# A change to a kernel

A Trainium2 kernel in raw Bass. Each change is traced through the code before it is run; then its result is given, and at the end why.

## The inputs

The reference program's inputs, by name, type and shape:

~~~text
L0_attn_inputs: float32 [4, 1024, 256]
L0_attn_attn_mask: bool [256, 256]
L0_attn_Wq: float32 [256, 256]
L0_attn_bq: float32 [256]
L0_attn_Wk: float32 [256, 256]
L0_attn_bk: float32 [256]
L0_attn_Wv: float32 [256, 256]
L0_attn_bv: float32 [256]
L0_attn_Wo: float32 [256, 256]
L0_attn_bo: float32 [256]
L0_attn_ln1_g: float32 [256]
L0_attn_ln1_b: float32 [256]
L0_attn_W1: float32 [256, 1024]
L0_attn_b1: float32 [1024]
L0_attn_W2: float32 [1024, 256]
L0_attn_b2: float32 [256]
L0_attn_ln2_g: float32 [256]
L0_attn_ln2_b: float32 [256]
L0_ffn_router_w: float32 [8, 256]
L0_ffn_expert_fc: float32 [8, 256, 1024]
L0_ffn_expert_proj: float32 [8, 256, 1024]
~~~

## The kernel

This version passes the check below. Parts that the changes do not touch are left out, as marked.

~~~python
from contextlib import ExitStack
import concourse.bass as bass
from concourse import mybir
ALU = mybir.AluOpType
ACT = mybir.ActivationFunctionType
F32 = mybir.dt.float32
I32 = mybir.dt.int32
AX_X, AX_XY = mybir.AxisListType.X, mybir.AxisListType.XY
P = 128
B, L, D = 4, 1024, 256
TOK = B * L
H, DH = 16, 16
F = 1024
E, HD = 8, 1024
EPS_FLOW, EPS_LN = 1e-6, 1e-5
KT = D // P
T = 512
NC = T // P
G = TOK // T
GPB = L // T
GPG = G // 2
NT = TOK // P
FT = F // P
HPT = P // DH
# ... lines 25 to 29 left out
UPT = P // UNIT
# ... lines 31 to 37 left out
MIXED_TILES = (11, 14, 17, 20, 23, 26, 29, 31, 33)
assert EARLY % 3 == 0 and len(MIXED_TILES) == MIXED and MIXED_TILES[-1] == SLOTS - 1
RING = 6
ROWS = 6
FULL_TILES = [j for j in range(SLOTS) if j not in MIXED_TILES]
UP_BUFFER = [n % 3 if n < EARLY else (n - EARLY) % 2 for n in range(FULL)]
def of_units(j):
    return j in MIXED_TILES
def mixed_of(j):
    return MIXED_TILES.index(j)
def full_of(j):
    return FULL_TILES.index(j)
def rows_in(j):
    return sum(16 * (UPT if of_units(n) else 1) for n in range(j % ROWS, j + 1, ROWS))
# ... lines 52 to 58 stand in the diff
    def wait(self, eng, g, k):
        value = g * self.per + k
        if not isinstance(value, int) or value > 0:
            eng.wait_ge(self.sem, value)
    def wait_if_any(self, eng, g, k):
        if 0 <= g < G:
            self.wait(eng, g, k)
EVENTS = {
# ... lines 67 to 73 stand in the diff
    "n1t": 2, "n1tc": 2, "w1": FT, "gelu": FT, "w2": FT, "r2": NC, "bs2": NC, "ba2": NC, "ve2": NC, "rs2": NC,
    "g2": NC, "r3": NC, "bs3": NC, "ba3": NC, "ve3": NC, "rs3": NC, "mr3": NC, "xr": NC,
    "xrt": NC, "xrtc": NC, "lgt": 1, "lgc": 1, "lgm": 1, "choose": 7, "count": 1, "place": 3, "acc": 1, "slot": 1,
}
PE_FIRST = [
    ("a_proj", 0, 0), ("a_proj", 0, 1), ("a_proj", 0, 2), ("a_proj", 0, 3), ("a_proj", 0, 4), ("a_proj", 0, 5),
    ("a_dots1", 0, 0), ("a_proj", 1, 0), ("a_share1", 0, 0), ("a_proj", 1, 1), ("a_proj", 1, 2), ("a_proj", 1, 3),
    ("a_proj", 1, 4), ("e_proj", 2, 0), ("a_dots2", 0, 0), ("a_proj", 1, 5), ("a_comp", 0, 0), ("e_proj", 2, 1),
    ("e_proj", 2, 2), ("p_share2", 0, 0), ("e_proj", 2, 3), ("p_pairs", 0, 0), ("p_kt", 0, 0), ("t_shift", 0, 0),
    ("p_mix", 0, 0), ("p_out", 0, 0), ("a_dots1", 1, 0), ("p_pairs", 0, 1), ("p_kt", 0, 1), ("p_mix", 0, 1),
    ("p_out", 0, 1), ("a_share1", 1, 0), ("p_kt", 0, 2), ("h_turn", 0, 0), ("h_turn", 0, 1), ("h_up", 0, 0),
    ("p_pairs", 0, 2), ("h_up", 0, 1), ("h_down", 0, 0), ("h_up", 0, 2), ("h_down", 0, 1), ("h_up", 0, 3),
    ("h_down", 0, 2), ("p_mix", 0, 2), ("a_dots2", 1, 0), ("h_down", 0, 3), ("p_out", 0, 2), ("h_up", 0, 4),
# ... lines 87 to 190 left out
def all_groups(first, order, last, steps):
    for name, g, i in first:
        steps[name](g, g % 2, i)
    for n in range(2, LAST_PERIODS):
        for name, i in order:
            g = n - LAG[name[0]]
            if 0 <= g < G:
# ... lines 198 to 200 left out
def build(nc, x_d, xT_d, wqkvo_d, bq_d, bk_d, bv_d, bo_d, g1_d, be1_d, w1_d, b1_d, w2_d, b2_d, g2_d, be2_d,
          g1c_d, be1c_d, rw_d, fc_d, pj_d, out_d):
    ctx = ExitStack()
    with ctx:
# ... lines 205 to 210 left out
        before = sb("before", [P, P])
# ... lines 212 to 234 left out
        def s1(name, shape, dt=F32):
            return sb(name, shape, dt, groups)
# ... lines 237 to 262 left out
        def s1(name, shape, dt=F32):
            return sb(name, shape, dt, part1)
# ... lines 265 to 267 left out
        head_of = s1("head_of", [P, HPT])
        head_at = s1("head_at", [P, NC, 4 * HPT])
        of_head = s1("of_head", [P, P])
        any_chunk, earlier = s1("any_chunk", [P, P]), s1("earlier", [P, P])
# ... lines 272 to 277 left out
        cc = s1("cc", [P, 2, KT, T])
        carry1, carry2 = s1("carry1", [P, 2 * KT]), s1("carry2", [P, 2 * KT])
        num, den = s1("num", [P, P]), s1("den", [P, P])
        recip, comp = s1("recip", [P, P]), s1("comp", [P, P])
        cons = s1("cons", [P, P])
        spread = s1("spread", [P, NC, P])
        total_ex = s1("total_ex", [P, L // T])
        empty = s1("empty", [P, ROW])
        in_block = s1("in_block", [P, 4])
        residue, chunk_of = s1("residue", [P, HPT]), s1("chunk_of", [P, NC])
        spare_room = s1("spare_room", [P, EARLY_ROOM])
        kT = s1("kT", [P, 2, KT, T])
        qs = s1("qs", [P, KT, T])
        vpad = s1("vpad", [P, 2, NC, H // 2, 4 * DH])
# ... lines 292 to 299 stand in the diff
        down_room = s1("down_room", [P, DOWN_ROOM])
        g1, be1 = s1("g1s", [P, D]), s1("be1s", [P, D])
# ... lines 302 to 308 stand in the diff
        def s2(name, shape, dt=F32):
            return sb(name, shape, dt, part2)
        xs = s2("xs", [P, ROWS, ROW])
        token = s2("token", [P, 3], I32)
        xsT = s2("xsT", [P, KT, P])
        relu = s2("relu", [P, 2, 512])
        act_own = [s2("act0", [P, FE, P]), s2("act1", [P, FE, P])]
        res, y = s2("res", [P, 3, D]), s2("y", [P, 3, D])
        mst, mmv = s2("mst", [P, 3, 6]), s2("mmv", [P, 3, 2])
        mvare, mrstd = s2("mvare", [P, 3, 1]), s2("mrstd", [P, 3, 1])
        fc = s2("fc", [P, 3, KT, HD])
        pj = s2("pj", [P, E, FE, D])
        down_units.append(s2("down_unit3", [P, FE, D]))
        part2.close()
        up_units.append(xrow[:].rearrange("p a c r -> p (a c r)")[:, 0:KT * HD].rearrange("p (k n) -> p k n", k=KT))
        up_units.append(fc[:, 2])
        actT = [act_own[0][:], act_own[1][:], hT[:].rearrange("p a (f t) -> p (a f) t", t=P)]
        bank = [ctx.enter_context(nc.psum_tensor(f"bank{n}", [P, 512], F32)) for n in range(8)]
        pa, ps0, ps1, pm, pc, pb, po0, po1 = bank
        SUMS, CARRY = 0, 128
        LOGITS = D
        EARLIER = LOGITS + NC * 32
        TOTAL = EARLIER + NC * E
        WITH_TOTAL = (NC + 1) * E
        BANK4 = [ps0, ps1, pa, pc]
        VALUE2 = [ps0, ps1]
        AHEAD4, AHEAD2 = [po0, po1, pm, po0], [po1, pm]
        def project_to(g):
            return (AHEAD4, AHEAD2) if g == 1 else (BANK4, VALUE2)
        def q_of(g, m):
            if g == 1:
                return r2[:, 2 * m:2 * m + 2].rearrange("p c d -> p (c d)")
            if g == 2:
                return (t2, r3)[m][:].rearrange("p c d -> p (c d)")
            return qT[:, m]
        def k_of(g, m):
# ... lines 345 to 347 left out
        HALF, REST = slice(0, T // 2), slice(T // 2, T)
        xs_d = nc.dram_tensor("routed_rows", [(E * NT + 1) * P, ROW], F32, kind="Internal").ap()
        ev = {name: Event(sem(name), per) for name, per in EVENTS.items()}
        S = {name: ev[name].sem for name in ev}
# ... lines 352 to 357 left out
        carry_tables_made = sem("carry_tables_made")
# ... lines 359 to 376 left out
        def apart(eng):
            eng.sem_inc(apart_sem, 1)
        def chunk(c):
            return slice(c * P, (c + 1) * P)
# ... lines 381 to 383 left out
        def diag(half, c):
            return vpad[:, half, c].rearrange("p j (e k) -> p j e k", k=DH)[:, :, 0:4:3, :]
        @block.sync
        def _(sp):
# ... lines 388 to 390 left out
            def load_rows_of(tile, src, done):
                sp.dma_start(tile[:], src.rearrange("(a n) -> a n", a=1).broadcast_to([P, D])).then_inc(done, 16)
# ... lines 393 to 421 left out
            def empty_tiles(g):
                for e in range(E):
                    at = e * NT + g * NC
                    sp.dma_start(tiles_d[:, at:at + NC, :], empty[:].unsqueeze(1).broadcast_to([P, NC, ROW]))\
                        .then_inc(gone[g // GPG], 16)
            sp.wait_ge(cleared, 1)
            sp.dma_start(tiles_d[:, E * NT:E * NT + 1, :], empty[:].unsqueeze(1).broadcast_to([P, 1, ROW]))\
                .then_inc(spare_in, 16)
            load_xT(2, 0)
            for g in range(G):
                empty_tiles(g)
            for g in range(2, G):
                if g + 1 < G:
# ... lines 435 to 438 left out
            def of_tile(table, j, most):
                at = table[0:1, j:j + 1] if isinstance(j, int) else table[0:1, bass.ds(j, 1)]
                return sp.value_load(at, min_val=0, max_val=most)
# ... lines 442 to 468 left out
            ev["kp"].wait(sp, G - 1, KT)
# ... lines 470 to 480 left out
            ev["wo"].wait(sp, G - 1, NC)
            ev["st"].wait(sp, G - 1, NC)
# ... lines 483 to 515 left out
        def _(pe):
            wq, wk, wv = (wqkv[:, n] for n in range(3))
            wo = wo_s[:]
            def project(g, half, n):
# ... lines 520 to 526 left out
                if n < 4:
# ... lines 528 to 535 left out
                    for k in range(KT):
# ... lines 537 to 539 left out
                        last = nc.tensor.matmul(four[n][:], w[:, k, chunk(m)], xT[:, half, k, :],
                                                start=(k == 0), stop=(k == KT - 1))
                else:
# ... lines 543 to 546 left out
                    for c in range(2):
                        for k in range(KT):
                            last = nc.tensor.matmul(two[n - 4][:, c * D:c * D + D],
                                                    xT[:, half, k, chunk(2 * (n - 4) + c)],
                                                    wv[:, k, :], start=(k == 0), stop=(k == KT - 1))
                last.then_inc(S["proj"], 5 if g == 2 and n == 4 else 1)
            def project_ahead(g, half, n):
# ... lines 554 to 558 left out
                for k in range(KT):
                    last = nc.tensor.matmul((po0, pb)[n % 2][:], (wk, wq)[n // 2][:, k, chunk(n % 2)], xT[:, half, k, :],
                                            start=(k == 0), stop=(k == KT - 1))
                last.then_inc(S["ahead"], 1)
            def dots(g, ready, done):
                ev[ready].wait(pe, g, 2)
                for c in range(NC):
                    for n in range(4):
                        last = nc.tensor.matmul(pc[32 * n:32 * n + 32, SUMS:SUMS + P], head_at[:, c, :],
                                                cc[:, n // 2, n % 2, chunk(c)], start=(c == 0), stop=(c == NC - 1),
                                                skip_group_check=True)
                last.then_inc(S[done], 1)
            def shares(done):
                for n in range(4):
                    rows = slice(32 * n, 32 * n + 32)
                    nc.tensor.matmul(BANK4[n][:], of_head[rows, :], spread[rows].rearrange("p c t -> p (c t)"),
                                     start=True, stop=True).then_inc(S[done], 1)
            def dots1(g, half, _):
                if g == 0:
                    pe.wait_ge(masks_done, HEAD_MASKS)
                ev["sm"].wait(pe, g - 1, 4)
                dots(g, "dot1", "hs1")
            def shifts(g, half, _):
                pe.wait_ge(w1_in, 16 * 4)
                ev["sig"].wait(pe, 2, 4)
                for f in range(FT):
                    for k in range(KT):
                        last = nc.tensor.matmul(pb[:, f:f + 1], w1[:, k, chunk(f)], be1c[:, k:k + 1], start=(k == 0),
                                                stop=(k == KT - 1), skip_group_check=True)
                last.then_inc(shifts_up, 1)
            def share1(g, half, _):
# ... lines 590 to 596 stand in the diff
                ev["v"].wait(pe, g, 4)
                shares("bc1")
            def dots2(g, half, _):
                ev["sm"].wait(pe, g - 1, 4 * 3)
                dots(g, "dot2", "hs2")
            def comp_carry(g, half, _):
                if g == 0:
                    pe.wait_ge(carry_tables_made, 1)
                    pe.wait_ge(masks_done, ALL_MASKS)
                ev["exps"].wait(pe, g, 2)
                ev["cons"].wait(pe, g, 1)
                ev["sm"].wait(pe, g - 1, 4 * NC)
                last = nc.tensor.matmul(pc[:, CARRY:CARRY + 1], earlier[:], total_ex[:, half:half + 1],
                                        start=True, stop=(half == 0))
                if half == 1:
                    last = nc.tensor.matmul(pc[:, CARRY:CARRY + 1], any_chunk[:], total_ex[:, 0:1],
                                            start=False, stop=True)
# ... lines 614 to 620 stand in the diff
                ev["csum"].wait(pe, g, 1)
                shares("bc3")
            def pairs(g, half, c):
                if c == 0:
                    ev["kp"].wait(pe, g, 2)
                    for par in range(2):
                        ev[f"qm{par}"].wait(pe, g, KT)
                    ev["sig"].wait_if_any(pe, g + 1, 4)
                    ev["v"].wait_if_any(pe, g + 1, 4)
                elif c == 1:
                    ev["rden"].wait_if_any(pe, g + 1, 1)
                elif c == 2:
# ... lines 633 to 639 stand in the diff
                    for i in range(4):
                        rows = slice(32 * i, 32 * i + 32)
                        last = nc.tensor.matmul(BANK4[i][:, m * 2 * P:(m + 1) * 2 * P], kT[rows, half, m, chunk(c)],
                                                qm[rows, :, m, chunk(c)], start=True, stop=True,
                                                skip_group_check=True)
                        if m == KT - 1:
                            last.then_inc(S["s"], 1)
            def turn_k(g, half, c):
                ev["xatc"].wait(pe, g, c)
                if c == 0:
                    ev["acc"].wait_if_any(pe, g - 3, 1)
                    ev["lgc"].wait_if_any(pe, g - 3, 1)
                else:
                    ev["xrtc"].wait_if_any(pe, g - 2, c)
                for m in range(KT):
                    last = nc.tensor.transpose(pm[:, chunk(m)], kT[:, half, m, chunk(c)], ident[:])
                last.then_inc(S["kt"], 1)
            def mix(g, half, c):
                fresh = half == 0 and c == 0
                if g == 0 and c == 0:
                    pe.wait_ge(tables_in, 16 * 9)
                ev["ktc"].wait(pe, g, c + 1)
                if not fresh:
# ... lines 663 to 672 stand in the diff
                        if m == 0:
                            ev["sm"].wait(pe, g, 4 * c + j + 1)
                        for e in range(2):
                            last = nc.tensor.matmul(
                                pm[32 * j:32 * j + 32, chunk(m)], vpad[:, half, c, 4 * m + j, 32 * e:32 * e + 32],
                                sm[:, j, 2 * m + e, :],
                                start=(fresh and m == 0 and e == 0), stop=False, skip_group_check=True)
                last.then_inc(S["av"], 1)
                for m in range(KT):
                    for j in range(HPT // 2):
                        at = m * P + 32 * j
                        last = nc.tensor.matmul(ps0[32 * j:32 * j + 32, 32 * m:32 * m + 32],
                                                ktok[:, c % 2, at:at + 32], diag(half, c)[:, 4 * m + j], start=True,
                                                stop=True, skip_group_check=True)
                last.then_inc(S["upd"], 1)
            def attn_out(g, half, c):
                ev["xatc"].wait(pe, g, c + 1)
                ev["sm"].wait(pe, g, 4 * c + 3)
                for m in range(KT):
                    last = nc.tensor.matmul(pa[:, 0:D], xat[:, c % 2, m, :], wo[:, m, :],
                                            start=(m == 0), stop=(m == KT - 1))
                last.then_inc(S["wo"], 1)
            def half_turn(g, half, m):
                ev["n1"].wait(pe, g, NC // 2)
                if m == 0:
                    if g == 0:
                        pe.wait_ge(w1_scaled, KT + 1)
                    ev["gelu"].wait(pe, g - 1, FT)
                else:
                    ev["half_tc"].wait(pe, g, 1)
                for c in range(NC // 2):
                    last = nc.tensor.transpose(pb[:, chunk(c)], n1[:, half, c, chunk(m)], ident[:])
                last.then_inc(S["half_t"], 1)
            def half_up(g, half, f):
# ... lines 707 to 710 left out
                for k in range(KT):
                    last = nc.tensor.matmul(pb[:, HALF], w1[:, k, chunk(f)], n1T[:, k, HALF], start=(k == 0),
                                            stop=(k == KT - 1), skip_group_check=True)
                last.then_inc(S["half_w1"], 1)
            def half_down(g, half, f):
# ... lines 716 to 721 left out
                for c in range(NC // 2):
                    last = nc.tensor.matmul(po0[:, c * D:c * D + D], hT[:, f % 2, chunk(c)], w2[:, f, :],
                                            start=(f == 0 and c == 0), stop=(f == FT - 1), skip_group_check=True)
                last.then_inc(S["half_w2"], 1)
            def turn(g, half, m):
# ... lines 727 to 731 left out
                for c in range(NC // 2, NC):
                    last = nc.tensor.transpose(pb[:, chunk(c)], n1[:, half, c, chunk(m)], ident[:])
                last.then_inc(S["n1t"], 1)
            def up_ffn(g, half, f):
# ... lines 736 to 739 left out
                for k in range(KT):
                    last = nc.tensor.matmul(pb[:, REST], w1[:, k, chunk(f)], n1T[:, k, REST],
                                            start=(k == 0), stop=(k == KT - 1), skip_group_check=True)
                last.then_inc(S["w1"], 1)
            def down_ffn(g, half, f):
# ... lines 745 to 749 left out
                for c in range(NC // 2, NC):
                    last = nc.tensor.matmul((po0, po1)[c // 2][:, (c % 2) * D:(c % 2) * D + D],
                                            hT[:, f % 2, chunk(c)], w2[:, f, :],
                                            start=(f == 0 and c % 2 == 0), stop=(f == FT - 1),
                                            skip_group_check=True)
                last.then_inc(S["w2"], 1)
            def route(g, half, c):
                ev["xr"].wait(pe, g, c + 1)
                ev["xatc"].wait_if_any(pe, g + 2, c + 1)
                if g + 2 >= G and c == 0:
# ... lines 760 to 763 left out
                for m in range(KT):
                    last = nc.tensor.transpose(pm[:, chunk(m)], xrow[:, half, c, chunk(m)], ident[:])
                last.then_inc(S["xrt"], 1)
            def logit(g, half, _):
                ev["xrtc"].wait(pe, g, NC)
                for m in range(KT):
                    for c in range(NC):
                        last = nc.tensor.matmul(pm[32 * c:32 * c + 32, 0:P], rw[:, m, :], xrT[:, c, m, :],
                                                start=(m == 0), stop=(m == KT - 1), skip_group_check=True)
                last.then_inc(S["lgt"], 1)
            def logit_back(g, half, _):
                ev["lgc"].wait(pe, g, 1)
                nc.tensor.transpose(pm[:, LOGITS:LOGITS + P], lgT[:], ident[:]).then_inc(S["lgm"], 1)
            def count(g, half, _):
                ev["choose"].wait(pe, g, 7)
                nc.tensor.matmul(pm[:, EARLIER:EARLIER + WITH_TOTAL], before[:],
                                 onehot[:, 1:NC + 2].rearrange("p c e -> p (c e)"), start=True, stop=False,
                                 skip_group_check=True)
                nc.tensor.matmul(pm[:, EARLIER + E:EARLIER + WITH_TOTAL], ones[:],
                                 running[:].rearrange("p c e -> p (c e)"), start=False, stop=True,
                                 skip_group_check=True).then_inc(S["count"], 1)
            h_bank, x_bank, o_bank, again = (ps0, ps1), pa, pc, (po0, po1)
# ... lines 786 to 792 stand in the diff
                for m in range(KT):
                    last = nc.tensor.transpose(x_bank[:, chunk(m)], xs[:, j % ROWS, chunk(m)], ident[:])
                last.then_inc(M["turned"].sem, 1)
            def free_hidden(j, n):
                if of_units(j - 1):
                    M["square"].wait(pe, mixed_of(j - 1), n + 1)
                else:
                    M["act"].wait(pe, j - 1, n + 1)
            def up(j):
                own = full_of(j)
                at = UP_BUFFER[own]
                pe.wait_ge(fc_in[at], 16 * UP_BUFFER[:own + 1].count(at))
                M["xsT"].wait(pe, j, 1)
                for n in range(2):
                    free_hidden(j, n)
                    for f in range(4):
                        for k in range(KT):
                            last = nc.tensor.matmul(h_bank[n][:, chunk(f)], fc[:, at, k, chunk(4 * n + f)],
                                                    xsT[:, k, :], start=(k == 0), stop=(k == KT - 1))
                    last.then_inc(M["up"].sem, 1)
            def unit(u):
                return slice(u * UNIT, (u + 1) * UNIT)
            def up_mixed(j):
# ... lines 816 to 818 left out
                for n in range(2):
                    free_hidden(j, n)
                    for k in range(KT):
                        for u in range(UPT):
                            last = nc.tensor.matmul(h_bank[n][unit(u), :], xsT[:, k, unit(u)],
                                                    up_units[(UPT * i + u) % RING][:, k, n * 512:n * 512 + 512],
                                                    start=(k == 0), stop=(k == KT - 1), skip_group_check=True)
                    last.then_inc(M["up"].sem, 1)
            def turn_hidden(j):
                if mixed_of(j) > 0:
                    M["act"].wait(pe, MIXED_TILES[mixed_of(j) - 1], 2)
                for n in range(2):
                    M["square"].wait(pe, mixed_of(j), n + 1)
                    for f in range(4):
                        last = nc.tensor.transpose(again[n][:, chunk(f)], relu[:, n, chunk(f)], ident[:])
                    last.then_inc(M["again"].sem, 1)
            def down(j, to=o_bank):
                own = pe.value_load(expert[0:1, full_of(j):full_of(j) + 1], min_val=0, max_val=E - 1)
                M["act"].wait(pe, j, 2)
                M["res"].wait(pe, j - 1, 1)
                for f in range(FE):
                    rows = pj[:, bass.ds(own, 1), f, :].rearrange("p a n -> p (a n)")
                    last = nc.tensor.matmul(to[:, 0:D], actT[j % 3][:, f, :], rows,
                                            start=(f == 0), stop=(f == FE - 1))
                last.then_inc(M["down"].sem, 1)
            def down_mixed(j, to):
# ... lines 845 to 849 left out
                for f in range(FE):
                    for u in range(UPT):
                        last = nc.tensor.matmul(to[unit(u), 0:D], actT[j % 3][:, f, unit(u)], down_units[u][:, f, :],
                                                start=(f == 0), stop=(f == FE - 1), skip_group_check=True)
# ... lines 854 to 881 left out
            down_mixed(SLOTS - 1, pm)
        @block.scalar
        def _(act):
# ... lines 885 to 917 left out
            def split_q(g, half, _):
                for m in range(KT):
                    ev["qp"].wait(act, g, m + 1)
                    ev["s"].wait(act, g - 1, 4 * NC)
                    nc.scalar.activation(qm[:, 0, m], qs[:, m], ACT.Copy, scale=parity[:, 0:1])\
                        .then_inc(S["qm0"], 1)
                    if g == 0 and m == KT - 1:
                        nc.scalar.activation(qm[:, 1, m], qs[:, m], ACT.Copy, scale=parity[:, 1:2])\
                            .then_inc(S["qm1"], 1)
            def take_k(g, half, c):
                ev["kt"].wait(act, g, c + 1)
                ev["upd"].wait(act, g, c - 1)
                nc.scalar.activation(ktok[:, c % 2, :], pm[:, 0:D], ACT.Copy).then_inc(S["ktc"], 1)
            def take_x(g, half, c):
                ev["av"].wait(act, g, c + 1)
                ev["wo"].wait(act, g, c - 1)
                nc.scalar.activation(two_flat(xat, c % 2), pm[:, 0:D], ACT.Copy).then_inc(S["xatc"], 1)
# ... lines 935 to 968 left out
            def turned_row(g, half, c):
                ev["xrt"].wait(act, g, c + 1)
                ev["lgt"].wait(act, g - 1, 1)
                nc.scalar.activation(xrT[:, c].rearrange("p a b -> p (a b)"), pm[:, 0:D], ACT.Copy)\
                    .then_inc(S["xrtc"], 1)
            def turned_logits(g, half, _):
                ev["lgt"].wait(act, g, 1)
                ev["lgm"].wait(act, g - 1, 1)
                nc.scalar.activation(lgT[:], pm[:, 0:P], ACT.Copy).then_inc(S["lgc"], 1)
# ... lines 978 to 982 left out
            def hidden(j):
                for n, src in enumerate((ps0, ps1)):
# ... lines 985 to 990 left out
            def take_down(i, u):
# ... lines 992 to 996 left out
                own = act.value_load(unit_expert[0:1, UPT * i + u:UPT * i + u + 1], min_val=0, max_val=E - 1)
                nc.scalar.activation(down_units[u][:], pj[:, bass.ds(own, 1)].rearrange("p a f n -> p (a f) n"), ACT.Copy)\
# ... lines 999 to 1030 left out
        def _(pool):
            made = [0]
            def make(ins):
                made[0] += 1
                ins.then_inc(masks, 1)
                pool.wait_ge(masks, made[0])
# ... lines 1037 to 1041 left out
            make(nc.gpsimd.memset(row_is[:], 0.0))
            keep_where(row_is[:], ALU.not_equal, 0, [[-1, P]], fill=1.0)
            whole = sm[:].rearrange("p a b t -> p (a b t)").bitcast(I32)[:, 0:L]
            make(nc.gpsimd.iota(whole, [[1, L]], base=1, channel_multiplier=0))
            make(nc.gpsimd.tensor_copy(count_up[:], whole))
            pool.sem_inc(masks_done, 1)
            for tile, inner in ((head_of, 1), (same_head, DH)):
                view = tile[:].rearrange("p (h d) -> p h d", d=inner)
                make(nc.gpsimd.memset(tile[:], 1.0))
                keep_where(view, ALU.is_ge, 0, [[-DH, HPT], [0, inner]])
                make(nc.gpsimd.affine_select(out=view, in_=view, compare_op=ALU.is_ge, fill=0.0, base=DH - 1,
                                             pattern=[[DH, HPT], [0, inner]], channel_multiplier=-1))
            make(nc.gpsimd.memset(head_at[:], 0.0))
            for c in range(NC):
                make(nc.gpsimd.tensor_copy(head_at[:, c, c * HPT:(c + 1) * HPT], head_of[:]))
# ... lines 1057 to 1060 left out
            make(nc.gpsimd.memset(below[:], 1.0))
            make(nc.gpsimd.affine_select(out=below[:].rearrange("p (a h) -> p a h", h=HPT),
                                         in_=below[:].rearrange("p (a h) -> p a h", h=HPT), compare_op=ALU.is_gt,
                                         fill=0.0, base=0, pattern=[[HPT, P // HPT], [0, HPT]],
                                         channel_multiplier=-1))
            pool.sem_inc(masks_done, 1)
            make(nc.gpsimd.memset(vpad[:], 0.0))
            pool.sem_inc(masks_done, 1)
# ... lines 1069 to 1077 left out
            for e in range(4, HPT, 2):
# ... lines 1079 to 1089 left out
            pool.sem_inc(masks_done, 1)
# ... lines 1091 to 1095 left out
            pool.sem_inc(cleared, 1)
            pool.wait_ge(tables_in, 16 * 9)
            make(nc.gpsimd.tensor_tensor(be1[:], be1[:], b2[:], ALU.add))
            def add_bo(g, half, _):
# ... lines 1100 to 1103 left out
                nc.gpsimd.tensor_tensor(xb[:], x[:, g % XBUF], bo[:].unsqueeze(1).broadcast_to([P, NC, D]), ALU.add)\
                    .then_inc(S["xb"], 1)
            def add_be2(g, half, _):
                ev["xb"].wait(pool, g, 1)
                nc.gpsimd.tensor_tensor(x[:, g % XBUF], x[:, g % XBUF], be2[:].unsqueeze(1).broadcast_to([P, NC, D]),
                                        ALU.add).then_inc(S["xe"], 1)
            def rsqrt(g, n, c):
                ev[f"ve{n + 1}"].wait(pool, g, c + 1)
                nc.gpsimd.tensor_tensor(rstd[:, n, c], vare[:, n, c], minus_half[:], ALU.pow)\
                    .then_inc(S[f"rs{n + 1}"], 1)
            def mean_times(g, n, c):
                ev[f"rs{n + 1}"].wait(pool, g, c + 1)
                apart(pool)
                nc.gpsimd.tensor_scalar(mean_rstd[:, n, c], mv[:, n, c, 0:1], rstd[:, n, c], -1.0, ALU.mult, ALU.mult)\
                    .then_inc(S[f"mr{n + 1}"], 1)
            def root1(g, half, c):
                rsqrt(g, 0, c)
                mean_times(g, 0, c)
            def scaled_h(g, half, c):
# ... lines 1123 to 1129 stand in the diff
            def root2(g, half, c):
                rsqrt(g, 1, c)
            def root3(g, half, c):
                rsqrt(g, 2, c)
                mean_times(g, 2, c)
            def split_q(g, half, _):
                for m in range(KT - 1 if g == 0 else KT):
                    ev["qp"].wait(pool, g, m + 1)
                    ev["s"].wait(pool, g - 1, 4 * NC)
                    apart(pool)
                    nc.gpsimd.tensor_scalar(qm[:, 1, m], qs[:, m], parity[:, 1:2], None, ALU.mult)\
                        .then_inc(S["qm1"], 1)
            def scatter(g, half, _):
# ... lines 1143 to 1164 left out
            def take_down(i, u):
                if i > 0:
                    M["down"].wait(pool, MIXED_TILES[i - 1], 1)
                own = pool.value_load(unit_expert[0:1, UPT * i + u:UPT * i + u + 1], min_val=0, max_val=E - 1)
                nc.gpsimd.tensor_copy(down_units[u][:], pj[:, bass.ds(own, 1)].rearrange("p a f n -> p (a f) n"))\
# ... lines 1170 to 1184 left out
        def _(dve):
            made = [0]
            def make(ins):
                made[0] += 1
                ins.then_inc(vector_ready, 1)
                dve.wait_ge(vector_ready, made[0])
            def places(a):
                make(nc.vector.tensor_tensor(normal_at[:, a],
                                             count_up[:, a * T:a * T + T].rearrange("p (c t) -> p c t", c=NC),
                                             chunk_of[:].unsqueeze(2).broadcast_to([P, NC, P]), ALU.mult))
            def counts(a):
                make(nc.vector.tensor_reduce(rnormal[:, a], normal_at[:, a].rearrange("p c t -> p t c"), AX_X, ALU.add))
                make(nc.vector.reciprocal(rnormal[:, a], rnormal[:, a]))
            def weights(a):
                make(nc.vector.tensor_copy(weight_at[0:64, a], chunk_of[0:64].unsqueeze(2).broadcast_to([64, NC, P])))
                make(nc.vector.tensor_copy(weight_at[64:P, a], normal_at[64:P, a]))
            dve.wait_ge(masks_done, COUNTING)
            make(nc.vector.tensor_reduce(residue[:], row_is[:].rearrange("p (a h) -> p h a", h=HPT), AX_X, ALU.add))
            make(nc.vector.tensor_reduce(chunk_of[:], row_is[:].rearrange("p (j c h) -> p c j h", c=NC, h=HPT), AX_XY,
                                         ALU.add))
            make(nc.vector.tensor_copy(of_head[:].rearrange("p (h d) -> p h d", d=DH),
                                       residue[:].unsqueeze(2).broadcast_to([P, HPT, DH])))
            places(0)
            assert made[0] == TABLES1
            counts(0)
            weights(0)
            def carry_tables(g, half, _):
                dve.wait_ge(masks_done, HEAD_MASKS)
                for n in range(4):
                    make(nc.vector.tensor_tensor(any_chunk[:, 32 * n:32 * n + 32].rearrange("p (c h) -> p c h", c=NC),
# ... lines 1215 to 1223 stand in the diff
                    places(1)
                elif i == 1:
                    weights(1)
                else:
                    counts(1)
            def first_xb(g, half, _):
                dve.wait_ge(x_in[0], 16)
                dve.wait_ge(tables_in, 16 * 9)
                nc.vector.tensor_tensor(xb[:], x[:, 0], bo[:].unsqueeze(1).broadcast_to([P, NC, D]), ALU.add)\
                    .then_inc(S["xb"], 1)
            def b1_shifted(g, half, _):
                dve.wait_ge(w1_in, 16 * 4)
                dve.wait_ge(shifts_up, 1)
                nc.vector.tensor_tensor(b1[:], pb[:, 0:FT], b1[:], ALU.add).then_inc(w1_scaled, 1)
            def scan(dst, src, start, done):
                nc.vector.tensor_tensor_scan(dst, ones_t[:], src, start, ALU.mult, ALU.add).then_inc(S[done], 1)
            def dot(g, w, other, done):
                if g > 0 and g <= 2:
                    for m in range(KT):
                        last = nc.vector.scalar_tensor_tensor(cc[:, w, m], (q_of, k_of)[w](g, m), EPS_FLOW, cc[:, w, m],
                                                              ALU.add, ALU.mult)
# ... lines 1245 to 1247 left out
                nc.vector.scalar_tensor_tensor(flat, other.rearrange("p m t -> p (m t)"), EPS_FLOW, flat,
                                               ALU.add, ALU.mult).then_inc(S[done], 1)
            def begin(g, half, n):
# ... lines 1251 to 1260 left out
                ev["upd"].wait(dve, g - 2, NC)
                ev["proj"].wait(dve, g, 5 + n)
                src = project_to(g)[1][n][:].rearrange("p (c j e d) -> p c j e d", c=2, e=2, d=DH)
                for c in range(2):
                    nc.vector.tensor_tensor(diag(half, 2 * n + c), src[:, c],
                                            bv[:].rearrange("p (j e d) -> p j e d", e=2, d=DH), ALU.add)\
                        .then_inc(S["v"], 1)
            def first_products(g, half, _):
                ev["scan1"].wait(dve, g, 4)
                nc.vector.tensor_copy(carry1[:].unsqueeze(2), cc[:, :, :, T - 1:T].rearrange("p w m t -> p (w m) t"))\
# ... lines 1271 to 1274 left out
            def spread_out(tile, at, half):
                return nc.vector.tensor_tensor(spread[:], tile[:].unsqueeze(1).broadcast_to([P, NC, P]), at[:, half],
                                               ALU.mult)
            def share1(g, half, _):
                ev["hs1"].wait(dve, g, 1)
                nc.vector.reciprocal(num[:], pc[:, SUMS:SUMS + P]).then_inc(S["rden"], 1)
                ev["rden"].wait(dve, g, 1)
                spread_out(num, normal_at, half).then_inc(S["cz"], 1)
            def scaled(g, half, _):
                for n in range(4):
                    w, m = n // 2, n % 2
                    ev["bc1"].wait(dve, g, n + 1)
                    nc.vector.tensor_tensor(cc[:, 1 - w, m], BANK4[n][:], (q_of, k_of)[w](g, m), ALU.mult)\
                        .then_inc(S["scaled"], 1)
            def second_scans(g, half, w):
# ... lines 1290 to 1296 left out
                nc.vector.tensor_copy(carry2[:].unsqueeze(2), cc[:, :, :, T - 1:T].rearrange("p w m t -> p (w m) t"))\
# ... lines 1298 to 1301 left out
            def conserve(g, half, _):
                ev["hs2"].wait(dve, g, 1)
                nc.vector.tensor_tensor(cons[:], pc[:, SUMS:SUMS + P], rnormal[:, half], ALU.mult)\
# ... lines 1305 to 1308 left out
            def scale_q(g, half, _):
# ... lines 1310 to 1315 left out
                nc.vector.tensor_tensor_scan(den[64:P], ones_t[64:P, 0:P], num[64:P], pc[64:P, CARRY:CARRY + 1],
                                             ALU.mult, ALU.add).then_inc(S["csum"], 1)
# ... lines 1318 to 1321 left out
                nc.vector.tensor_tensor(comp[:], recip[:], num[:], ALU.mult).then_inc(S["comp"], 1)
                ev["comp"].wait(dve, g, 1)
                spread_out(comp, weight_at, half).then_inc(S["s3"], 1)
            def scaled_q(g, half, _):
                ev["av"].wait(dve, g - 1, NC)
                for m in range(KT):
                    ev["bc3"].wait(dve, g, m + 1)
                    nc.vector.tensor_tensor(qs[:, m], BANK4[m][:], q_of(g, m), ALU.mult).then_inc(S["qp"], 1)
                for m in range(KT):
                    ev["bc3"].wait(dve, g, 3 + m)
                    if g == 2:
                        ev["s"].wait(dve, 0, 4 * NC)
                        ev["kt"].wait(dve, 0, NC)
                    nc.vector.tensor_tensor(kT[:, half, m], BANK4[2 + m][:], k_of(g, m), ALU.mult)\
                        .then_inc(S["kp"], 1)
            def mask(g, half, i):
                c, n = i // 4, i % 4
                ev["av"].wait(dve, g, c)
                ev["s"].wait(dve, g, i + 1)
                nc.vector.tensor_tensor(sm[:, n], BANK4[n][:].rearrange("p (h t) -> p h t", h=4),
                                        upto[:].unsqueeze(1).broadcast_to([P, 4, P]), ALU.mult).then_inc(S["sm"], 1)
            def stats(g, n, src, c):
                nc.vector.bn_stats(bst[:, n, c], src).then_inc(S[f"bs{n + 1}"], 1)
                ev[f"bs{n + 1}"].wait(dve, g, c + 1)
                nc.vector.bn_aggr(mv[:, n, c], bst[:, n, c]).then_inc(S[f"ba{n + 1}"], 1)
                ev[f"ba{n + 1}"].wait(dve, g, c + 1)
                nc.vector.tensor_scalar(vare[:, n, c], mv[:, n, c, 1:2], EPS_LN, None, ALU.add)\
# ... lines 1349 to 1362 stand in the diff
                ev["n1"].wait(dve, g - 1, c + 1)
                nc.vector.tensor_tensor(r1[:, c], pa[:, 0:D], xb[:, c], ALU.add)\
                    .then_inc(S["r1"], 1)
                ev["r1"].wait(dve, g, c + 1)
                stats(g, 0, r1[:, c], c)
            def add_h(g, chunks, bank_of):
                for c in chunks:
                    ev["h1b"].wait(dve, g, c + 1)
                    ev["g2"].wait(dve, g - 1, c + 1)
                    nc.vector.tensor_tensor(r2[:, c], bank_of[:, (c % 2) * D:(c % 2) * D + D], h1b[:, half_of(g), c],
                                            ALU.add).then_inc(S["r2"], 1)
            def half_of(g):
                return g % 2
# ... lines 1376 to 1381 left out
            def second_sums(g, half, c):
                ev["r2"].wait(dve, g, c + 1)
                stats(g, 1, r2[:, c], c)
                nc.vector.scalar_tensor_tensor(t2[:, c % 2], r2[:, c], mv[:, 1, c, 0:1], g2[:],
                                               ALU.subtract, ALU.mult).then_inc(S["g2"], 1)
            def third_sums(g, half, c):
# ... lines 1388 to 1391 left out
                nc.vector.scalar_tensor_tensor(r3[:, c % 2], t2[:, c % 2], rstd[:, 1, c], x[:, g % XBUF, c],
                                               ALU.mult, ALU.add).then_inc(S["r3"], 1)
                ev["r3"].wait(dve, g, c + 1)
                stats(g, 2, r3[:, c % 2], c)
            def over_e(tile, n):
                return tile[:].unsqueeze(2).broadcast_to([P, n, E])
            def over_t(tile, n):
                return tile[:].unsqueeze(1).broadcast_to([P, n, E])
            def choose(g, half, _):
                lg = pm[:, LOGITS:LOGITS + P].rearrange("p (c r) -> p c r", r=32)[:, :, 0:E]
                ev["lgm"].wait(dve, g, 1)
                nc.vector.tensor_reduce(best[:], lg, AX_X, ALU.max).then_inc(S["choose"], 1)
# ... lines 1404 to 1406 left out
                nc.vector.tensor_tensor(key[:], hit[:], over_t(early, NC), ALU.mult).then_inc(S["choose"], 1)
                ev["choose"].wait(dve, g, 3)
                nc.vector.tensor_reduce(first[:], key[:], AX_X, ALU.min).then_inc(S["choose"], 1)
# ... lines 1410 to 1418 left out
            def place_rows(g, half, _):
                ev["count"].wait(dve, g, 1)
                ev["acc"].wait(dve, g - 1, 1)
                nc.vector.tensor_tensor(place[:], pm[:, EARLIER:EARLIER + NC * E].rearrange("p (c e) -> p c e", e=E),
                                        over_t(acc, NC), ALU.add).then_inc(S["place"], 1)
                ev["place"].wait(dve, g, 1)
                nc.vector.tensor_tensor(place_own[:], place[:], onehot[:, 1:NC + 1], ALU.mult).then_inc(S["place"], 1)
                nc.vector.tensor_tensor(acc[:], pm[:, TOTAL:TOTAL + E], acc[:], ALU.add).then_inc(S["acc"], 1)
                ev["place"].wait(dve, g, 2)
                nc.vector.tensor_reduce(slot_f[:], place_own[:], AX_X, ALU.add).then_inc(S["place"], 1)
# ... lines 1429 to 1438 left out
            def tiles(tiles_of, free, at_first, expert_to, place_to, n, spare):
                p, ef, ov = passed[:, 0:n], expert_f[:, 0:n], over[:, 0:n]
                step(nc.vector.tensor_tensor_scan(end[:], ones[:, 0:E], tiles_of[:], 0.0, ALU.mult, ALU.add))
                step(nc.vector.tensor_tensor(p, tile_at[:, 0:n].unsqueeze(2).broadcast_to([P, n, E]), over_t(end, n),
                                             ALU.is_ge))
                step(nc.vector.tensor_reduce(ef, p, AX_X, ALU.add))
                step(nc.vector.tensor_scalar(expert_to, ef, float(E - 1), None, ALU.min))
                step(free(unused[:]))
                step(nc.vector.tensor_tensor(p, p, over_t(unused, n), ALU.mult))
                step(nc.vector.tensor_reduce(ov, p, AX_X, ALU.add))
                step(nc.vector.tensor_tensor(ov, ov, at_first, ALU.add))
                step(nc.vector.tensor_scalar(place_to, ov, float(spare), None, ALU.min))
            def early_tiles():
# ... lines 1452 to 1456 left out
                tiles(filled, lambda out: nc.vector.tensor_scalar(out, filled[:], -1.0, float(NT), ALU.mult, ALU.add),
# ... lines 1458 to 1462 left out
                step(nc.vector.scalar_tensor_tensor(begin_late[:], taken[:], float(P), begin_at[:], ALU.mult, ALU.add))
                step(nc.vector.tensor_scalar(room[:], taken[:], -1.0, float(NT), ALU.mult, ALU.add))
# ... lines 1465 to 1467 left out
            def late_tiles(g, half, _):
                ev["acc"].wait(dve, G - 1, 1)
# ... lines 1470 to 1477 left out
            def units_left(g, half, _):
# ... lines 1479 to 1482 left out
                step(nc.vector.scalar_tensor_tensor(begin_late[:], taken[:], float(P), begin_at[:], ALU.mult, ALU.add))
# ... lines 1484 to 1487 left out
                step(nc.vector.tensor_scalar(taken[:], taken[:], float(UPT), None, ALU.mult))
                step(nc.vector.tensor_scalar(room[:], taken[:], -1.0, float(NT * UPT), ALU.mult, ALU.add))
# ... lines 1490 to 1495 left out
            def square(j):
                if j == 2:
                    ev["w2"].wait(dve, G - 1, FT)
                for n, src in enumerate((ps0, ps1)):
# ... lines 1500 to 1503 left out
                    nc.vector.tensor_tensor(actT[j % 3][:, 4 * n:4 * n + 4, :].rearrange("p f t -> p (f t)"), src[:],
                                            relu[:, n], ALU.mult).then_inc(M["act"].sem, 1)
            def square_mixed(j):
                for n, src in enumerate((ps0, ps1)):
                    M["relu"].wait(dve, j, n + 1)
                    nc.vector.tensor_tensor(relu[:, n], src[:], relu[:, n], ALU.mult).then_inc(M["square"].sem, 1)
            def finish(j, made_in=pc):
# ... lines 1511 to 1525 left out
                nc.vector.tensor_scalar(y[:, s], res[:, s], mmv[:, s, 0:1], mrstd[:, s], ALU.subtract, ALU.mult)\
# ... lines 1527 to 1539 left out
            finish(SLOTS - 1, pm)
# ... lines 1541 to 1548 left out
def kernel(**inputs):
# ... lines 1550 to 1553 left out
    rows = a["L0_attn_inputs"].reshape(TOK, D)
    def columns(vector):
        return vector.reshape(-1, P).T
    laid = {
        "x": rows.reshape(NT, P, D).transpose(1, 0, 2),
        "xT": rows.T.reshape(KT, P, TOK).transpose(1, 0, 2),
# ... lines 1560 to 1577 left out
~~~

## The check

Each version is built for the chip and then run in the instruction-level simulator with its race detector on. The run must end, and the outputs must be finite and agree with the reference within bounds. A version can fail by a data race, a semaphore race, a deadlock, NaN or inf, wrong values, a read of memory that it has not written, or a refusal by the build. The simulator fills memory that was never written with NaN and refuses most reads of bytes that still belong to an earlier tile. The race detector takes semaphore waits and drains, with what follows from them, as order. Queue order serves between TensorE's matmuls and transposes, except in the row-tile case below; on another engine it does not order a compute instruction's write after an earlier compute instruction's read, whatever the distance. It also counts as data races, when nothing orders them, two engines on one PSUM bank and 32-partition quadrant, reads included; two matmuls from different row tiles of one tiling mode into one bank and quadrant; and two Pool instructions in which different Q7 cores both read or both write the same 16 partitions, the cores being counted from each operand's start partition. A wait on an engine's compute instruction covers its earlier compute instructions. Most reads of SBUF or PSUM bytes last written under another tensor's name are refused, padding included.

## Change 1, to the kernel above

~~~diff
--- before.py
+++ after.py
@@ -52,7 +52,7 @@
 def next_of_buffer(n):
     return next((m for m in range(n + 1, FULL) if UP_BUFFER[m] == UP_BUFFER[n]), None)
 LAST_PERIODS = G + 1
-EARLY_ROOM, DOWN_ROOM = 904, 3170
+EARLY_ROOM, DOWN_ROOM = 904, 2882
 class Event:
     def __init__(self, sem, per):
         self.sem, self.per = sem, per
@@ -67,7 +67,7 @@
     "proj": 6, "sig": 4, "v": 4, "scan1": 4, "carry1": 1, "dot1": 2, "ahead": 4, "hs1": 1, "rden": 1, "cz": 1,
     "bc1": 4, "scaled": 4, "scan2": 4, "carry2": 1, "dot2": 2, "hs2": 1, "cons": 1,
     "clip": 1, "exps": 2, "cum": 1, "al0": 1, "csum": 1, "csr": 1, "comp": 1, "s3": 1, "bc3": 4, "qp": 2, "kp": 2,
-    "qm0": KT, "qm1": KT, "kt": NC, "ktc": NC, "s": 4 * NC, "sm": 4 * NC, "av": NC, "upd": NC, "sttmp": NC,
+    "qm0": KT, "qm1": KT, "kt": NC, "ktc": NC, "s": 4 * NC, "sm": 4 * NC, "av": NC, "upd": NC, "summed": NC,
     "st": NC, "xatc": NC, "wo": NC, "xb": 1, "xe": 1, "r1": NC, "bs1": NC, "ba1": NC, "ve1": NC, "rs1": NC, "mr1": NC, "n1": NC,
     "hg": NC, "h1b": NC,
     "half_t": 2, "half_tc": 2, "half_w1": FT, "half_gelu": FT, "half_w2": FT,
@@ -292,8 +292,8 @@
         qm = s1("qm", [P, 2, KT, T])
         sm = s1("sm", [P, 4, 4, P])
         ktok = s1("ktok", [P, 2, D])
-        state, sttmp = s1("state", [P, KT, 2 * DH]), s1("sttmp", [P, KT, 2 * DH])
-        own_head = s1("own_head", [P, 2 * DH])
+        summed, state = s1("summed", [P, KT, 2 * DH]), s1("state", [P, KT, P])
+        same_head = s1("same_head", [P, P])
         xat = s1("xat", [P, 2, KT, P])
         wo_s = s1("wo", [P, KT, D])
         bo = s1("bos", [P, D])
@@ -302,7 +302,7 @@
         xb = s1("xb", [P, NC, D])
         r1, hg = s1("r1", [P, NC, D]), s1("hg", [P, 2, D])
         begin_room = hg[:].rearrange("p c d -> p (c d)")
-        row_is, below, same_head = (begin_room[:, n * P:(n + 1) * P] for n in range(3))
+        row_is, below = (begin_room[:, n * P:(n + 1) * P] for n in range(2))
         count_up = r1[:].rearrange("p c d -> p (c d)")
         part1.close()
         part2 = ExitStack()
@@ -590,7 +590,7 @@
                 if g == 0:
                     pe.wait_ge(vector_ready, TABLES1)
                 ev["cz"].wait(pe, g, 1)
-                ev["sttmp"].wait(pe, g - 1, 2)
+                ev["summed"].wait(pe, g - 1, 2)
                 ev["r1"].wait(pe, g - 1, 2)
                 ev["sm"].wait(pe, g - 1, 4 * 2)
                 ev["sig"].wait(pe, g, 4)
@@ -614,7 +614,7 @@
                 last.then_inc(S["cum"], 1)
             def share2(g, half, _):
                 ev["s3"].wait(pe, g, 1)
-                ev["sttmp"].wait(pe, g - 1, NC)
+                ev["summed"].wait(pe, g - 1, NC)
                 ev["r1"].wait(pe, g - 1, NC)
                 ev["sm"].wait(pe, g - 1, 4 * NC)
                 ev["scaled"].wait(pe, g, 4)
@@ -633,7 +633,7 @@
                     ev["scaled"].wait_if_any(pe, g + 1, 4)
                 else:
                     ev["cons"].wait_if_any(pe, g + 1, 1)
-                ev["sttmp"].wait(pe, g, c)
+                ev["summed"].wait(pe, g, c)
                 ev["r1"].wait(pe, g, c)
                 ev["sm"].wait(pe, g, 4 * c)
                 for m in range(KT):
@@ -663,10 +663,8 @@
                     ev["st"].wait(pe, g, c)
                     apart(pe)
                     for m in range(KT):
-                        for j in range(HPT // 2):
-                            rows = slice(32 * j, 32 * j + 32)
-                            nc.tensor.matmul(pm[rows, chunk(m)], state[rows, m, :], qs[rows, m, chunk(c)],
-                                             start=(m == 0), stop=False, skip_group_check=True)
+                        nc.tensor.matmul(pm[:, chunk(m)], state[:, m, :], qs[:, m, chunk(c)], start=(m == 0), stop=False,
+                                         skip_group_check=True)
                 ev["v"].wait(pe, g, 4)
                 for m in range(KT):
                     for j in range(HPT // 2):
@@ -786,7 +784,7 @@
             def turn_rows(j):
                 if j == 0:
                     ev["r1"].wait(pe, G - 1, NC)
-                    ev["sttmp"].wait(pe, G - 1, NC)
+                    ev["summed"].wait(pe, G - 1, NC)
                     ev["sm"].wait(pe, G - 1, 4 * NC)
                 pe.wait_ge(xs_in[j % ROWS], rows_in(j))
                 M["xsT"].wait(pe, j - 1, 1)
@@ -1123,7 +1121,7 @@
                 ev["n1"].wait(pool, g, c + 1)
                 ev["r2"].wait(pool, g - 2, c + 1)
                 if g == 0 and c == 0:
-                    pool.wait_ge(carry_tables_made, 2)
+                    pool.wait_ge(carry_tables_made, 1)
                 nc.gpsimd.tensor_tensor(hg[:, c % 2], n1[:, half, c], g1[:], ALU.mult).then_inc(S["hg"], 1)
                 ev["hg"].wait(pool, g, c + 1)
                 nc.gpsimd.tensor_tensor(h1b[:, half, c], hg[:, c % 2], be1[:], ALU.add).then_inc(S["h1b"], 1)
@@ -1215,9 +1213,6 @@
                                                  residue[:].unsqueeze(1).broadcast_to([P, NC, HPT]),
                                                  in_block[:, n:n + 1].unsqueeze(2).broadcast_to([P, NC, HPT]), ALU.mult))
                 make(nc.vector.tensor_tensor(earlier[:], any_chunk[:], below[:], ALU.mult))
-                dve.sem_inc(carry_tables_made, 1)
-                make(nc.vector.tensor_reduce(own_head[:], same_head[:].rearrange("p (j n) -> p n j", n=2 * DH), AX_X,
-                                             ALU.add))
                 dve.sem_inc(carry_tables_made, 1)
             def second_tables(g, half, i):
                 if i == 0:
@@ -1349,14 +1344,17 @@
                     .then_inc(S[f"ve{n + 1}"], 1)
             def mix(g, half, c):
                 ev["upd"].wait(dve, g, c + 1)
-                nc.vector.tensor_tensor(sttmp[:], ps0[:, 0:KT * 2 * DH].rearrange("p (m n) -> p m n", m=KT),
-                                        own_head[:].unsqueeze(1).broadcast_to([P, KT, 2 * DH]), ALU.mult)\
-                    .then_inc(S["sttmp"], 1)
-                ev["sttmp"].wait(dve, g, c + 1)
+                own = ps0[:, 0:KT * 2 * DH].rearrange("p (m n) -> p m n", m=KT)
                 if half == 0 and c == 0:
-                    nc.vector.tensor_copy(state[:], sttmp[:]).then_inc(S["st"], 1)
+                    nc.vector.tensor_copy(summed[:], own).then_inc(S["summed"], 1)
                 else:
-                    nc.vector.tensor_tensor(state[:], state[:], sttmp[:], ALU.add).then_inc(S["st"], 1)
+                    nc.vector.tensor_tensor(summed[:], summed[:], own, ALU.add).then_inc(S["summed"], 1)
+                ev["summed"].wait(dve, g, c + 1)
+                nc.vector.tensor_tensor(
+                    state[:].rearrange("p m (j n) -> p m j n", n=2 * DH),
+                    summed[:].unsqueeze(2).broadcast_to([P, KT, HPT // 2, 2 * DH]),
+                    same_head[:].rearrange("p (j n) -> p j n", n=2 * DH).unsqueeze(1)
+                    .broadcast_to([P, KT, HPT // 2, 2 * DH]), ALU.mult).then_inc(S["st"], 1)
             def first_sums(g, half, c):
                 ev["xb"].wait(dve, g, 1)
                 ev["wo"].wait(dve, g, c + 1)
~~~

### Trace

1. Hunks in diff order.
   - `DOWN_ROOM` 3170 → 2882.
   - Event `sttmp` becomes `summed`, still NC = 4 per group.
   - `state` [P,2,32], `sttmp` [P,2,32] and `own_head` [P,32] are replaced by `summed` [P,2,32], `state` [P,2,128] and `same_head` [P,128].
   - `same_head` leaves `begin_room` (the bytes of `hg`); `row_is` and `below` stay.
   - TensorE waits in `share1`, `share2`, `pairs` and `turn_rows` are renamed.
   - TensorE `mix`: eight K=32 state matmuls become two K=128, M=128 ones into `pm`.
   - Pool `scaled_h` waits `carry_tables_made` ≥ 1, not 2.
   - `carry_tables` loses the `own_head` reduce and one `sem_inc`.
   - Vector `mix` accumulates `summed` from `ps0`, then writes `state` as `summed` times `same_head`.

2. Space. The old trio takes 64 + 64 + 32 = 160 words per partition; the new one takes 64 + 256 + 128 = 448. The growth is 288 words, and 3170 − 2882 = 288. Everything from `g1` onward keeps its address. Only `xat`, `wo_s` and `bo` move, up by 1152 bytes, into what was `down_room`. Part 2 later overlays this area. Does an early part-2 load now meet `wo_s` or `bo`? The printed waits `ev["wo"].wait(sp, G - 1, NC)` and `ev["st"].wait(sp, G - 1, NC)` belong to late loads, but which expert slice follows which wait is left out, as are some part-1 sizes. This remains unsettled; the total does not grow.

3. Who writes `same_head`? The Pool loop `for tile, inner in ((head_of, 1), (same_head, DH))` does a memset to 1 and two selects, each through `make`, which waits for completion. `view` is [P,8,16]: entry (p,q) stays 1 where p//16 = q//16. In program order this precedes `below`. `carry_tables` waits `masks_done` ≥ `HEAD_MASKS` and then reads `below`, so the earlier masks are complete too. Vector `mix` reads `same_head` later on that same engine, under the name it was written with.

4. `carry_tables_made`. There is now one increment, placed after `make(... earlier[:], any_chunk[:], below[:] ...)`, which waits for that read to finish. Pool's first `hg` write overwrites `row_is` and `below`. `row_is` was read by the makes before `places(0)`, and `below` by the last make before the increment. The old second increment protected `same_head`'s reader, but those bytes no longer lie in `hg`. Waiting for 1 covers every printed reader that is left. `comp_carry` also waits 1. `TABLES1` is asserted before `carry_tables`, so one fewer `make` does not change it.

5. Values. `ps0[32j.., 32m..]` holds k-by-v products for two heads, 32 columns each. `summed` adds them over chunks unmasked. `state[p,m,32j+n] = summed[p,m,n] * same_head[p,32j+n]`. For p = 40 (head 2) only q = 32..47 is nonzero: j = 1, n = 0..15, which is the head's own value half. Head 3, p = 50, gives q = 48..63, n = 16..31. As stationary operand, output row q is the sum over p of state[p,q]·qs[p,t], nonzero only in q's head. This equals the old four 32-row products. Masking after the sum gives the same result, since the mask is 0/1 and the sums are finite.

6. Accumulation flags in `pm`. In a non-fresh trip the m = 0 matmul has `start=True` over 128 output partitions, clearing all four quadrants' bits in the bank. The m = 1 matmul, `start=False`, finds its columns clear and overwrites. The `vpad` matmuls then add on both column halves. The Trainium skill's PSUM page states exactly this: clear by bank and quadrant, then overwrite where the bit is clear. In a fresh trip the state pair is skipped and `start=(fresh and m == 0 and e == 0)` does the clearing per quadrant. K is now 128 for state and `vpad` alike, so no row tiles remain among the `pm` writes in this function.

7. Operand legality. The output free dims (m,j,n) are contiguous. in0 steps are 32, 0, 1; in1 steps are 0, 32, 1. That is three free dims at most, and `begin` already uses three on an output: `diag` steps 64, 48, 1. The Trainium skill's page on DVE scalar operands names a layout of three 3-D patterns. Both inputs are SBUF starting at partition 0. The `summed` add has only `ps0` from PSUM. All are fp32.

8. Vector order inside a trip, g = 0, c = 0: after `upd` ≥ 1, copy into `summed`; wait `summed` ≥ 1; write `state`, `st` = 1. At c = 1: wait `upd` ≥ 2, `summed` += `ps0`. Is this write ordered after the c = 0 multiply's read of `summed`? TensorE's `mix` at c = 1 waits `st` ≥ 1 before the work whose last matmul raises `upd` to 2, and Vector waits that. The chain closes it, as it does for the `state` write over the earlier `state` write.

9. Fresh group, g = 2, c = 0: TensorE does not wait `st` here, so that chain is absent. The earlier reader is the multiply at g = 1, c = 3. Vector's `first_sums` waits `ev["r1"].wait(dve, g, c + 1)` on its own later work; a wait on an engine's compute instruction covers its earlier compute instructions. The printed function names alone do not give the interleaving, but `r1`, `bs1` and `ba1` waits on Vector run once per chunk, many before the g = 2 copy.

10. TensorE's reads of `state` against Vector's next write: the state matmuls of trip c precede the `upd` matmul in the same queue, and the Vector page's warning against trusting queue order does not apply, because Vector waits on the semaphore. In group 1, c = 0, `st.wait(pe, 1, 0)` means value 4, so all of group 0's updates are in. At g = 7, c = 3 the final `state` is written and `st` reaches 32, as before.

11. `ps0` reuse. The waits in `share1` (2), `share2` (NC), `pairs` (c) and `turn_rows` now wait the instruction that reads `ps0`, namely the `summed` copy or add. The multiply after it touches SBUF only. `summed` adds no wait on TensorE beyond `upd`, so no new cycle appears. Per-group counts stay 4 for both events.

12. Weighing. The values, flags, semaphores and operand shapes close. The riskiest new access is the `summed` overwrite after the multiply's read, closed by `st` → `mix` → `upd`. The remaining doubt is the 288-word shift of `xat`, `wo_s` and `bo` against part-2 loads whose gates are not printed. The compensating constant makes a conflict less likely. The forecast is a pass.

Verdict before the run: it passes the check (chance of passing: 82 in 100).

### Result

The version passed the check. It also gave the right result on a Trainium2 chip.

## Why change 1 passed

A near version failed with a data race:

~~~text
PsumBankConflict: PSUM bank conflict (core 0): PE WRITE(bank4) and the earlier DVE READ(bank4) both use PSUM bank 4, partitions 0-31, and nothing orders them: the earlier instruction is DVE instruction #68 and engine PE is only synchronized with DVE instructions through #67.
Prior Instruction I-11742 : DVE TensorTensor wait:S[upd]>=1 out=[dt.float32@state_set:[[256, 128], [1, 256]]] in=[dt.float32@bank4_set+256:[[512, 128], [32, 2], [0, 4], [1, 32]], dt.float32@same_head_set:[[128, 128], [0, 2], [1, 128]]] op=AluOpType.mult  update:S[st]++1
[cut]
~~~

From that version to this one (the hunks that bear on the fault; 5 others are left out):

~~~diff
--- before.py
+++ after.py
@@ -326,5 +326,5 @@
         bank = [ctx.enter_context(nc.psum_tensor(f"bank{n}", [P, 512], F32)) for n in range(8)]
         pa, ps0, ps1, pm, pc, pb, po0, po1 = bank
-        SUMS, CARRY, STATE = 0, 128, 256
+        SUMS, CARRY = 0, 128
         LOGITS = D
         EARLIER = LOGITS + NC * 32
@@ -591,4 +591,5 @@
                     pe.wait_ge(vector_ready, TABLES1)
                 ev["cz"].wait(pe, g, 1)
+                ev["summed"].wait(pe, g - 1, 2)
                 ev["r1"].wait(pe, g - 1, 2)
                 ev["sm"].wait(pe, g - 1, 4 * 2)
@@ -632,4 +634,5 @@
                 else:
                     ev["cons"].wait_if_any(pe, g + 1, 1)
+                ev["summed"].wait(pe, g, c)
                 ev["r1"].wait(pe, g, c)
                 ev["sm"].wait(pe, g, 4 * c)
@@ -677,6 +680,6 @@
                     for j in range(HPT // 2):
                         at = m * P + 32 * j
-                        last = nc.tensor.matmul(pc[32 * j:32 * j + 32, STATE + 32 * m:STATE + 32 * m + 32],
-                                                ktok[:, c % 2, at:at + 32], diag(half, c)[:, 4 * m + j], start=fresh,
+                        last = nc.tensor.matmul(ps0[32 * j:32 * j + 32, 32 * m:32 * m + 32],
+                                                ktok[:, c % 2, at:at + 32], diag(half, c)[:, 4 * m + j], start=True,
                                                 stop=True, skip_group_check=True)
                 last.then_inc(S["upd"], 1)
@@ -1341,8 +1345,13 @@
             def mix(g, half, c):
                 ev["upd"].wait(dve, g, c + 1)
+                own = ps0[:, 0:KT * 2 * DH].rearrange("p (m n) -> p m n", m=KT)
+                if half == 0 and c == 0:
+                    nc.vector.tensor_copy(summed[:], own).then_inc(S["summed"], 1)
+                else:
+                    nc.vector.tensor_tensor(summed[:], summed[:], own, ALU.add).then_inc(S["summed"], 1)
+                ev["summed"].wait(dve, g, c + 1)
                 nc.vector.tensor_tensor(
                     state[:].rearrange("p m (j n) -> p m j n", n=2 * DH),
-                    pc[:, STATE:STATE + KT * 2 * DH].rearrange("p (m n) -> p m n", m=KT).unsqueeze(2)
-                    .broadcast_to([P, KT, HPT // 2, 2 * DH]),
+                    summed[:].unsqueeze(2).broadcast_to([P, KT, HPT // 2, 2 * DH]),
                     same_head[:].rearrange("p (j n) -> p j n", n=2 * DH).unsqueeze(1)
                     .broadcast_to([P, KT, HPT // 2, 2 * DH]), ALU.mult).then_inc(S["st"], 1)
~~~

The place most easily broken is the Vector read of the update bank against TensorE's next write there. The rule comes from the message, and the Trainium skill's PSUM page agrees: two engines on one bank and quadrant need an order, even at different columns.

The near version kept the update in `pc` (bank 4) at `STATE`, and the Vector multiply in `mix` read it directly, as the message's `bank4_set+256` shows. Its first `upd` wait is 1, so this is group 0, chunk 0. `dots` also writes `pc`. After `p_mix` 0,0 `PE_FIRST` has `p_out`, which writes `pa`, then `a_dots1` for group 1, whose `ev["sm"].wait(pe, g - 1, 4)` covers masks but not that multiply. The message does not name the TensorE instruction; that matmul is the likely one.

This version writes the update to `ps0`, so no update read touches the bank of `dots`. The `summed` copy or add is its only reader, and the next `ps0` writers wait for it: `ev["summed"].wait(pe, g, c)` in `pairs`, `ev["summed"].wait(pe, g - 1, 2)` in `share1`, and the `summed` waits in `share2` and `turn_rows`. The kernel before the change was protected the same way, by `sttmp` on the same bank.

The trace in hindsight. The forecast was right. Step 11 decided it: the waits moved to `summed`, the instruction that reads `ps0`. It did not ask about the `project` writes to that bank, whose waits are left out.

Step 12 is false in "closed by `st` → `mix` → `upd`": at chunk 0 of groups 2, 4 and 6 `fresh` is true, so TensorE skips the `st` wait, as step 9 itself says. There the printed order runs through the masks: `pairs` at chunk 0 waits for all of the previous group's `summed`, so this group's masks stand after that group's last multiply in Vector's queue, and TensorE's `mix` waits for their `sm` before it raises `upd`. Step 9 named `r1`, `bs1` and `ba1`, whose place in Vector's order is left out.

The counts recompute: 160 and 448 words, growth 288, 1152 bytes, `st` at 32. The pass settles step 2's doubt about the shifted buffers and step 9's order for the simulator. The chip run gave the right result.

To carry over. When a PSUM result moves to another bank or gets another reader, list every TensorE write to that whole bank, at any columns, and find for each the wait that covers the last Vector read.
